# A change to a kernel

A Trainium2 kernel in Tile for eight cores. Each change is traced through the code before it is run; then its result is given, and at the end why.

## The inputs

From the reference program:

~~~python
kernel_name = 'mk_decoder_postln_d1_seqx_r8_d47cce'
~~~

The reference program's inputs, by name, type and shape, before any split over the cores:

~~~text
x: bfloat16 [16, 128, 256]
ctx_512: bfloat16 [16, 128, 64]
L0_xattn_Wq: bfloat16 [256, 256]
L0_xattn_Wkv_expand: bfloat16 [512, 64]
L0_xattn_Wout: bfloat16 [256, 256]
L0_ffn_gate_w: bfloat16 [256, 32]
L0_ffn_w_gate: bfloat16 [32, 256, 96]
L0_ffn_w_up: bfloat16 [32, 256, 96]
L0_ffn_w_down: bfloat16 [32, 96, 256]
~~~

## The kernel

This version passes the check below. Lines that stand in the diff are not repeated here, as marked.

~~~python
import ml_dtypes
import numpy as np
import concourse.bass as bass
from concourse import mybir
from concourse.masks import make_identity
BF = mybir.dt.bfloat16
F32 = mybir.dt.float32
ALU = mybir.AluOpType
ACTF = mybir.ActivationFunctionType
AX = mybir.AxisListType
PSUM = bass.MemoryType.PSUM
EPS = 1e-5
def input_shard_spec():
    return {
        "x": (("core_a", "core_b", "hbm"), None, None),
        "ctx_512": (("core_a", "core_b", "hbm"), None, None),
    }
def _token_of_partition():
    p = np.arange(128)
    return (p // 64) * 64 + 2 * (p % 32) + (p // 32) % 2
def _pack(parts):
    off, cols, n = {}, [], 0
    for k, v in parts.items():
        off[k] = (n, v.shape[1])
        n += v.shape[1]
        cols.append(v)
    return np.concatenate(cols, 1).astype(ml_dtypes.bfloat16), off
def _constants():
    tok = _token_of_partition()
    p = np.arange(128)
    vone = np.repeat(p[:, None] // 32 == np.arange(4)[None, :], 2, 1).astype(float)
    wrong = np.zeros((128, 2, 4, 2))
    for half in range(2):
        wrong[:, :, :, half] = (1e30 * (tok % 2 != half))[:, None, None]
    tri = np.zeros((128, 129))
    tri[:, :128] = tok[:, None] < tok[None, :]
    tri[:, 128] = 1.0
    sel = np.zeros((128, 4, 128))
    for g in range(4):
        sel[p % 32 == g, g] = 1.0
    eb = np.zeros((128, 8, 4, 32))
    for e in range(32):
        eb[e, e // 4, e % 4] = 1.0
    causal = np.where(p[None, :] > tok[:, None], -1e30, 0.0)
    turned = [np.stack([np.roll(v, -32 * d, axis=0) for d in range(4)], 1) for v in (causal, causal.T)]
    first = {
        "vone": vone,
        "wrong": wrong.reshape(128, -1),
        "turned": turned[0].reshape(128, -1),
        "turnedT": turned[1].reshape(128, -1),
    }
    second = {
        "sel": sel.reshape(128, -1),
        "tri": tri,
        "eb": eb.reshape(128, -1),
# ... lines 56 to 63 stand in the diff
    gw, wgate, wup, wdown = (ins["L0_ffn_" + k] for k in ("gate_w", "w_gate", "w_up", "w_down"))
    ENG = mybir.EngineType
    packs, hm_np = _constants()
    cdram = [nc.inline_tensor(p, name=f"cpack{i}") for i, (p, _) in enumerate(packs)]
    hdram = nc.inline_tensor(hm_np, name="hpack")
    pref = np.zeros((8, 2, 16), np.float32)
    for r in range(8):
        for b in range(2):
            pref[r, b, : 2 * r + b] = 1.0
    pdram = nc.inline_tensor(pref.reshape(8, 32), name="ppack")
    with (
        tc.sbuf_pool(name="const", bufs=1) as cp,
        tc.psum_pool(name="ps", bufs=1) as pp,
    ):
        uid = [0]
        def bank(k, shape, dtype=F32):
            uid[0] += 1
            return pp.tile(shape, dtype, name=f"ps{uid[0]}", offset=2048 * k)
        def sb(shape, dtype, name):
            return cp.tile(shape, dtype, name=name)
        xn = [sb([128, 256], BF, f"xn{b}") for b in range(2)]
        xp = [sb([128, 256], BF, f"xp{b}") for b in range(2)]
        xv = [sb([128, 4, 256], BF, f"xv{b}") for b in range(2)]
        cpk = [sb(list(p.shape), BF, f"cpk{i}") for i, (p, _) in enumerate(packs)]
        ctxs = sb([128, 2, 64], BF, "ctxs")
        wkvn = sb([128, 4, 64], BF, "wkvn")
        wqn = sb([128, 2, 256], BF, "wqn")
        won = sb([128, 2, 256], BF, "won")
        gws = sb([128, 2, 32], BF, "gws")
        hm = sb([128, 2], F32, "hm")
        ident_t = sb([128, 128], BF, "ident")
        ident = ident_t[:]
        nc.sync.dma_start(out=xn[0][:], in_=x[0])
# ... lines 97 to 123 stand in the diff
        nc.gpsimd.dma_start(
            out=prf[:].rearrange("e b t -> e (b t)"),
            in_=pdram[bass.ds(pid, 1), :].to_broadcast([32, 32]),
        )
        wgs = sb([128, 2, 3072], BF, "wgs")
        wus = sb([128, 2, 3072], BF, "wus")
        wds = sb([128, 8, 3, 256], BF, "wds")
        for q in range(2):
            e0 = q * 16
            for ws, wd in ((wgs, wgate), (wus, wup)):
                for c in range(2):
                    nc.sync.dma_start(
                        out=ws[:, c, e0 * 96 : e0 * 96 + 1536].rearrange("p (e i) -> p e i", i=96),
                        in_=wd[e0 : e0 + 16].rearrange("e (p c) i -> c p e i", c=2)[c],
                    )
        nc.sync.dma_start(
            out=wds[:].rearrange("p t k h -> p t (k h)"),
            in_=wdown[:, :, :].rearrange("e i h -> (e i h)").rearrange("(t p f) -> p t f", t=8, p=128),
        )
        def C(i, name, p=128):
            o, w = packs[i][1][name]
            return cpk[i][:p, o : o + w]
        turned = [C(0, n).rearrange("p (d k) -> p d k", d=4) for n in ("turned", "turnedT")]
        def add_mask(banks, which, order):
            for g in range(4):
# ... lines 149 to 155 stand in the diff
                        start=True,
                        stop=False,
                        tile_position=(m * 32, g * 32),
# ... lines 159 to 200 stand in the diff
                for d in range(4):
# ... lines 202 to 208 stand in the diff
                            start=True,
                            stop=True,
# ... lines 211 to 245 stand in the diff
                            start=True,
# ... lines 247 to 270 stand in the diff
        negm = [sb([128, 128], BF, f"negm{b}") for b in range(2)]
        for b in range(2):
            nc.gpsimd.memset(negm[b][:], 0.0)
# ... lines 274 to 335 stand in the diff
                        start=ic == 0,
# ... lines 337 to 428 stand in the diff
        mx = sb([128, 2, 8], F32, "mx")
        lm = sb([128, 2, 32], F32, "lm")
        wt_sb = sb([32, 2, 128], BF, "wtt")
        def router(b):
            k0 = 4 * b
# ... lines 434 to 482 stand in the diff
        h3 = [sb([128, 8, 3, 128], BF, f"h3_{b}") for b in range(2)]
        silu_n = [0]
        def experts_up(b):
            h2f = h2[b][:].rearrange("p t k f -> p (t k f)")
            for j in range(6):
                kg, ku = ((0, 1), (2, 3))[silu_n[0] % 2]
                silu_n[0] += 1
                pg = bank(kg, [128, 4, 128])
                pu = bank(ku, [128, 4, 128])
                for w, pt in ((wgs, pg), (wus, pu)):
# ... lines 493 to 507 stand in the diff
            with tc.collective(replica_groups=[list(range(8))], shared_outs=[call[:]], sems=1) as cc:
                (recv,) = cc.sems
                inc = cc.remote_dma_broadcast_einops(
# ... lines 511 to 548 stand in the diff
                    .unsqueeze(2)
                    .to_broadcast([128, 2, 3, 128]),
                    ALU.mult,
# ... lines 552 to 570 stand in the diff
                inc = cc.remote_dma_broadcast_einops(
                    every[:], mine[:], remote_sem=recv, repeat="R p f -> S p R f"
                )
                cc.wait_inc(recv, inc, acquire=[every[:]])
            for s in range(2):
# ... lines 576 to 596 stand in the diff
~~~

## The check

Each version is built for the chip and then run in the instruction-level simulator with its race detector on. The run must end, and the outputs must be finite and agree with the reference within bounds. A version can fail by a data race, a semaphore race, a deadlock, NaN or inf, wrong values, a read of memory that it has not written, or a refusal by the build. The simulator fills memory that was never written with NaN and refuses most reads of bytes that still belong to an earlier tile. Tile gives a tile its slot at its first write; tiles of one tag take their slots in the order in which the code first writes them, while other ready work may be reordered; a deadlock over slots is found when the kernel is built.

## Change 1, to the kernel above

~~~diff
--- before.py
+++ after.py
@@ -56,8 +56,17 @@
     }
     hm = (p[:, None] // 16 % 2 == np.arange(2)[None, :]).astype(np.float32)
     return [_pack(q) for q in (first, second)], hm
+class _InOrder:
+    def __init__(self, tc, engine):
+        self._tc, self._engine = tc, engine
+    def __getattr__(self, name):
+        call = getattr(self._engine, name)
+        def issue(*args, **kwargs):
+            return self._tc.keep_in_program_order(call(*args, **kwargs))
+        return issue
 def kernel(tc, ins, outs):
     nc = tc.nc
+    pe, act, dve = (_InOrder(tc, e) for e in (nc.tensor, nc.scalar, nc.vector))
     out = outs[0]
     x, ctx = ins["x"], ins["ctx_512"]
     wq, wkv, wo = ins["L0_xattn_Wq"], ins["L0_xattn_Wkv_expand"], ins["L0_xattn_Wout"]
@@ -97,27 +106,28 @@
         nc.scalar.preload_act_table_set("natural_log_exp_and_others")
         make_identity(nc, ident)
         nc.gpsimd.dma_start(out=hm[:], in_=hdram[:, :])
+        mhalf = sb([128, 1], F32, "mhalf")
+        nc.gpsimd.memset(mhalf[:], -0.5)
+        epst = sb([128, 1], F32, "epst")
+        nc.gpsimd.memset(epst[:], EPS)
         nc.sync.dma_start(out=xn[1][:], in_=x[1])
         nc.scalar.dma_start(out=ctxs[:], in_=ctx[:, :, :].rearrange("b s c -> s b c"))
         nc.scalar.dma_start(out=wkvn[:], in_=wkv[:, :].rearrange("(a p) c -> p a c", p=128))
-        def load_xv(b):
-            v = x[b].rearrange("(s j par) c -> j s (par c)", s=2, par=2)
+        nc.sync.dma_start(out=wqn[:], in_=wq[:, :].rearrange("(a p) c -> p a c", p=128))
+        nc.scalar.dma_start(out=won[:], in_=wo[:, :].rearrange("(a p) c -> p a c", p=128))
+        nc.sync.dma_start(out=cpk[0][:], in_=cdram[0][:, :])
+        for b in range(2):
             for m in range(4):
                 nc.sync.dma_start(
-                    out=xv[b][m * 32 : m * 32 + 32, :, :].rearrange("j (s p) c -> j s (p c)", s=2), in_=v
-                )
-        def load_xp(b, eng):
+                    out=xv[b][m * 32 : m * 32 + 32, :, :].rearrange("j (s p) c -> j s (p c)", s=2),
+                    in_=x[b].rearrange("(s j par) c -> j s (par c)", s=2, par=2),
+                )
             for s in range(2):
-                v = x[b, s * 64 : s * 64 + 64, :].rearrange("(i par) c -> par i c", par=2)
-                eng.dma_start(out=xp[b][s * 64 : s * 64 + 64, :], in_=v)
-        nc.sync.dma_start(out=cpk[0][:], in_=cdram[0][:, :])
-        load_xv(0)
-        load_xp(0, nc.gpsimd)
-        nc.sync.dma_start(out=wqn[:], in_=wq[:, :].rearrange("(a p) c -> p a c", p=128))
-        load_xv(1)
-        load_xp(1, nc.gpsimd)
+                nc.gpsimd.dma_start(
+                    out=xp[b][s * 64 : s * 64 + 64, :],
+                    in_=x[b, s * 64 : s * 64 + 64, :].rearrange("(i par) c -> par i c", par=2),
+                )
         nc.sync.dma_start(out=cpk[1][:], in_=cdram[1][:, :])
-        nc.sync.dma_start(out=won[:], in_=wo[:, :].rearrange("(a p) c -> p a c", p=128))
         nc.sync.dma_start(out=gws[:], in_=gw[:, :].rearrange("(p c) e -> p c e", c=2))
         pid = nc.gpsimd.partition_id()
         prf = sb([32, 2, 16], F32, "prf")
@@ -149,7 +159,7 @@
                 for r in order:
                     m = (r + g) % 4
                     rows = slice(m * 32, m * 32 + 32)
-                    nc.tensor.matmul(
+                    pe.matmul(
                         banks[r][g * 32 : g * 32 + 32].rearrange("p o h k -> p (o h) k"),
                         ident[rows, rows],
                         turned[which][rows, (g - m) % 4].unsqueeze(1).to_broadcast([32, 4, 128]),
@@ -159,42 +169,41 @@
                     )
         sel = C(1, "sel").rearrange("p (h k) -> p h k", h=4)
         eb = C(1, "eb", 32).rearrange("e (t f) -> e t f", t=8)
-        mhalf = sb([128, 1], F32, "mhalf")
-        nc.gpsimd.memset(mhalf[:], -0.5)
-        epst = sb([128, 1], F32, "epst")
-        nc.gpsimd.memset(epst[:], EPS)
         def layernorm(z, o, tag, on_act):
+            yield
             st = sb([128, 6], F32, "st" + tag)
-            nc.vector.bn_stats(st[:], z)
+            dve.bn_stats(st[:], z)
             ag = sb([128, 2], F32, "ag" + tag)
-            nc.vector.bn_aggr(ag[:], st[:])
+            dve.bn_aggr(ag[:], st[:])
             rs = sb([128, 1], F32, "rs" + tag)
+            yield
             if on_act:
                 ln = sb([128, 1], F32, "ln" + tag)
-                nc.scalar.activation(ln[:], ag[:, 1:2], ACTF.Ln, bias=epst[:])
-                last_exp.append(nc.scalar.activation(rs[:], ln[:], ACTF.Exp, scale=-0.5))
+                act.activation(ln[:], ag[:, 1:2], ACTF.Ln, bias=epst[:])
+                act.activation(rs[:], ln[:], ACTF.Exp, scale=-0.5)
             else:
                 ve = sb([128, 1], F32, "ve" + tag)
-                nc.vector.tensor_scalar(ve[:], ag[:, 1:2], EPS, None, ALU.add)
+                dve.tensor_scalar(ve[:], ag[:, 1:2], EPS, None, ALU.add)
                 nc.gpsimd.tensor_tensor(rs[:], ve[:], mhalf[:], ALU.pow)
-            nc.vector.tensor_scalar(o, z, ag[:, 0:1], rs[:], ALU.subtract, ALU.mult)
+            yield
+            dve.tensor_scalar(o, z, ag[:, 0:1], rs[:], ALU.subtract, ALU.mult)
         x1n = [None, None]
-        last_exp = []
         def tokens(g):
             return slice(g // 2 * 64 + g % 2, g // 2 * 64 + g % 2 + 63, 2)
         def self_attention(b):
             k0 = 4 * b
             pxt = bank(k0, [128, 2, 128], BF)
             for c in range(2):
-                nc.tensor.transpose(pxt[:, c, :], xn[b][:, c * 128 : c * 128 + 128], ident)
+                pe.transpose(pxt[:, c, :], xn[b][:, c * 128 : c * 128 + 128], ident)
             xT = sb([128, 2, 128], BF, f"xT{b}")
             for par in range(2):
-                nc.scalar.activation(
+                act.activation(
                     xT[:].rearrange("p c (i r) -> p c i r", r=2)[:, :, :, par],
                     pxt[:].rearrange("p c (i r) -> p c i r", r=2)[:, :, :, par],
                     ACTF.Copy,
                     scale=hm[:, par : par + 1],
                 )
+            yield
             s1 = bank(k0, [128, 4, 512])
             s1v = s1[:, :, 0:64].rearrange("p m (c j) -> p m c j", c=2)
             for c in range(2):
@@ -202,7 +211,7 @@
                     for g in range(4):
                         m = (g + d) % 4
                         v = xT[m * 32 : m * 32 + 32, c, tokens(g)]
-                        nc.tensor.matmul(
+                        pe.matmul(
                             s1[g * 32 : g * 32 + 32, m, c * 32 : c * 32 + 32],
                             v,
                             v,
@@ -211,35 +220,37 @@
                             tile_position=(m * 32, g * 32),
                         )
             m1 = sb([128, 4, 2], F32, f"m1{b}")
-            nc.vector.tensor_reduce(m1[:], s1v, AX.X, ALU.max)
+            dve.tensor_reduce(m1[:], s1v, AX.X, ALU.max)
+            yield
             s1s = sb([128, 2, 4, 32], F32, f"s1s{b}")
-            nc.vector.tensor_tensor(
+            dve.tensor_tensor(
                 s1s[:].rearrange("p c m j -> p m c j"),
                 s1v,
                 m1[:].unsqueeze(3).to_broadcast([128, 4, 2, 32]),
                 ALU.subtract,
             )
+            yield
             p1t = sb([128, 256], BF, f"p1t{b}")
-            last_exp.append(
-                nc.scalar.activation(p1t[:], s1s[:].rearrange("p c m j -> p (c m j)"), ACTF.Exp, scale=0.25)
-            )
+            act.activation(p1t[:], s1s[:].rearrange("p c m j -> p (c m j)"), ACTF.Exp, scale=0.25)
             ppt = bank(k0, [128, 2, 128], BF)
             for c in range(2):
-                nc.tensor.transpose(ppt[:, c, :], p1t[:, c * 128 : c * 128 + 128], ident)
+                pe.transpose(ppt[:, c, :], p1t[:, c * 128 : c * 128 + 128], ident)
+            yield
             pT = sb([128, 2, 128], BF, f"pT{b}")
-            nc.scalar.copy(pT[:], ppt[:])
+            act.copy(pT[:], ppt[:])
+            yield
             o1 = bank(k0, [128, 4, 512])
             den = o1[:, 1, 256:272].rearrange("p (m c h) -> p m c h", m=4, c=2)
-            nc.tensor.matmul(
+            pe.matmul(
                 den.rearrange("p m c h -> p (m c h)"), ident, C(0, "wrong"), start=True, stop=False
             )
             for c in range(2):
-                nc.tensor.matmul(den[:, :, c, :], pT[:, c, :], C(0, "vone"), start=False, stop=c == 1)
+                pe.matmul(den[:, :, c, :], pT[:, c, :], C(0, "vone"), start=False, stop=c == 1)
             for c in range(2):
                 for d in range(4):
                     for g in range(4):
                         m = (g + d) % 4
-                        nc.tensor.matmul(
+                        pe.matmul(
                             o1[g * 32 : g * 32 + 32, m, c * 32 : c * 32 + 32],
                             pT[m * 32 : m * 32 + 32, c, g * 32 : g * 32 + 32],
                             xv[b][m * 32 : m * 32 + 32, g, c * 128 + m * 32 : c * 128 + m * 32 + 32],
@@ -247,24 +258,26 @@
                             stop=True,
                             tile_position=(m * 32, g * 32),
                         )
+            yield
             r1 = sb([128, 4, 4], F32, f"r1{b}")
-            nc.vector.reciprocal(r1[:], den.rearrange("p m c h -> p m (c h)"))
+            dve.reciprocal(r1[:], den.rearrange("p m c h -> p m (c h)"))
             a1 = sb([128, 4, 4, 16], F32, f"a1{b}")
-            nc.vector.tensor_tensor(
+            dve.tensor_tensor(
                 a1[:],
                 o1[:, :, 0:64].rearrange("p m (q f) -> p m q f", q=4),
                 r1[:].unsqueeze(3).to_broadcast([128, 4, 4, 16]),
                 ALU.mult,
             )
             z1 = sb([128, 256], F32, f"z1{b}")
-            nc.vector.tensor_tensor(
+            dve.tensor_tensor(
                 z1[:].rearrange("p (c m f) -> p c m f", c=2, m=4),
                 a1[:].rearrange("p m (c h) f -> p c m (h f)", c=2),
                 xp[b][:].rearrange("p (c m f) -> p c m f", c=2, m=4),
                 ALU.add,
             )
             x1n[b] = sb([128, 256], BF, f"x1n{b}")
-            layernorm(z1[:], x1n[b][:], f"1{b}", True)
+            yield from layernorm(z1[:], x1n[b][:], f"1{b}", True)
+            yield
         kb = sb([128, 2, 2, 2, 128], BF, "kb")
         vaug = sb([128, 2, 16, 17], BF, "va")
         nc.gpsimd.memset(vaug[:, :, :, 16:17], 1.0)
@@ -274,62 +287,73 @@
         wqT = sb([128, 2, 256], BF, "wqT")
         woT = sb([128, 2, 256], BF, "woT")
         kvT = {}
-        def transposed_weight(wn, wt, k):
+        def weight_transposes(wn, k):
             pt = bank(k, [128, 2, 256], BF)
             for ic in range(2):
                 for oc in range(2):
-                    nc.tensor.transpose(
+                    pe.transpose(
                         pt[:, ic, oc * 128 : oc * 128 + 128], wn[:, oc, ic * 128 : ic * 128 + 128], ident
                     )
-            nc.scalar.copy(wt[:], pt[:])
-        def prep_kv_weights():
+            return pt
+        def prep():
             p0 = bank(4, [64, 2, 128], BF)
             for b in range(2):
-                nc.tensor.transpose(p0[:, b, :], ctxs[:, b, :], ident)
+                pe.transpose(p0[:, b, :], ctxs[:, b, :], ident)
             ctxT = sb([64, 256], BF, "ctxT")
-            nc.scalar.copy(ctxT[:], p0[:].rearrange("p b k -> p (b k)"))
+            act.copy(ctxT[:], p0[:].rearrange("p b k -> p (b k)"))
             p1 = bank(5, [64, 4, 128], BF)
             for a in range(4):
-                nc.tensor.transpose(p1[:, a, :], wkvn[:, a], ident)
+                pe.transpose(p1[:, a, :], wkvn[:, a], ident)
             wkvT = sb([64, 512], BF, "wkvT")
-            nc.scalar.copy(wkvT[:], p1[:].rearrange("p a f -> p (a f)"))
-            kvT["c"], kvT["w"] = ctxT, wkvT
-        def prep_kv():
-            ctxT, wkvT = kvT["c"], kvT["w"]
+            dve.tensor_copy(wkvT[:], p1[:].rearrange("p a f -> p (a f)"))
+            yield
             pk = bank(6, [128, 2, 256])
             for oc in range(2):
-                nc.tensor.matmul(
+                pe.matmul(
                     pk[:, oc, :], wkvT[:, oc * 128 : oc * 128 + 128], ctxT[:], start=True, stop=True
                 )
+            pv = bank(7, [128, 2, 256])
+            for b in range(2):
+                pe.matmul(
+                    pv[:, b, :], ctxT[:, b * 128 : b * 128 + 128], wkvT[:, 256:512], start=True, stop=True
+                )
+            yield
             for half in range(2):
-                nc.scalar.activation(
+                act.activation(
                     kb[:, :, half].rearrange("p o b k -> p o (b k)"),
                     pk[:],
                     ACTF.Copy,
                     scale=hm[:, half : half + 1],
                 )
-            pv = bank(7, [128, 2, 256])
-            for b in range(2):
-                nc.tensor.matmul(
-                    pv[:, b, :], ctxT[:, b * 128 : b * 128 + 128], wkvT[:, 256:512], start=True, stop=True
-                )
-            nc.scalar.copy(
+                yield
+            act.copy(
                 vaug[:, :, :, 0:16].rearrange("p b h c -> p (b h) c"),
                 pv[:].rearrange("p b (h c) -> p (b h) c", h=16),
             )
+            yield
+            ptq = weight_transposes(wqn, 4)
+            dve.tensor_copy(wqT[:], ptq[:])
+            yield
+            pto = weight_transposes(won, 5)
+            act.copy(woT[:], pto[:])
+            yield
         x2n = [None, None]
         x2T = [sb([128, 2, 128], BF, f"x2T{b}") for b in range(2)]
         def cross_attention(b):
             k0 = 4 * b
             px1 = bank(k0, [128, 2, 128], BF)
             for c in range(2):
-                nc.tensor.transpose(px1[:, c, :], x1n[b][:, c * 128 : c * 128 + 128], ident)
+                pe.transpose(px1[:, c, :], x1n[b][:, c * 128 : c * 128 + 128], ident)
             x1T = sb([128, 2, 128], BF, f"x1T{b}")
-            nc.scalar.copy(x1T[:], px1[:])
-            pq = bank(k0 + 1, [128, 2, 128])
+            act.copy(x1T[:], px1[:])
+            order = (1, 2, 3, 0)
+            s2 = {r: bank(k0 + r, [128, 2, 2, 128]) for r in (1, 2, 3)}
+            add_mask(s2, 0, (1, 2, 3))
+            yield
+            pq = bank(k0, [128, 2, 128])
             for oc in range(2):
                 for ic in range(2):
-                    nc.tensor.matmul(
+                    pe.matmul(
                         pq[:, oc, :],
                         wqT[:, ic, oc * 128 : oc * 128 + 128],
                         x1T[:, ic, :],
@@ -337,92 +361,112 @@
                         stop=ic == 1,
                     )
             qT = sb([128, 2, 128], BF, f"qT{b}")
-            nc.scalar.copy(qT[:], pq[:])
-            s2 = [bank(k0 + r, [128, 2, 2, 128]) for r in range(4)]
-            add_mask(s2, 0, (2, 3, 1, 0))
-            for oc in range(2):
-                for r in range(4):
-                    rows = slice(r * 32, r * 32 + 32)
-                    nc.tensor.matmul(
-                        s2[r][:, oc],
-                        qT[rows, oc, :],
-                        kb[rows, oc, :, b, :],
-                        start=False,
-                        stop=oc == 1,
-                        tile_position=(r * 32, 0),
-                    )
-            for r in range(4):
-                nc.vector.tensor_reduce(
+            act.copy(qT[:], pq[:])
+            yield
+            for rs in ((1, 2, 3), (0,)):
+                if rs == (0,):
+                    s2[0] = bank(k0, [128, 2, 2, 128])
+                    add_mask(s2, 0, rs)
+                for oc in range(2):
+                    for r in rs:
+                        rows = slice(r * 32, r * 32 + 32)
+                        pe.matmul(
+                            s2[r][:, oc],
+                            qT[rows, oc, :],
+                            kb[rows, oc, :, b, :],
+                            start=False,
+                            stop=oc == 1,
+                            tile_position=(r * 32, 0),
+                        )
+            yield
+            for r in order:
+                dve.tensor_reduce(
                     negm[b][:, r * 32 : r * 32 + 4].rearrange("p (o h) -> p o h", o=2),
                     s2[r][:],
                     AX.X,
                     ALU.max,
                     negate=True,
                 )
+                yield
+            s3 = {}
+            def masked_scores(rs):
+                for r in rs:
+                    s3[r] = bank(k0 + r, [128, 2, 2, 128])
+                add_mask(s3, 1, rs)
+                for j in range(4):
+                    for r in rs:
+                        rows = slice(r * 32, r * 32 + 32)
+                        pe.matmul(
+                            s3[r][:, j // 2, j % 2, :],
+                            kb[rows, j // 2, j % 2, b, :],
+                            qT[rows, j // 2, :],
+                            start=False,
+                            stop=False,
+                            tile_position=(r * 32, 0),
+                        )
+            def less_max(rs):
+                for j in range(4):
+                    for r in rs:
+                        rows = slice(r * 32, r * 32 + 32)
+                        pe.matmul(
+                            s3[r][:, j // 2, j % 2, :],
+                            sel[rows, j, :],
+                            nmT[rows, :],
+                            start=False,
+                            stop=j == 3,
+                            tile_position=(r * 32, 0),
+                        )
+            masked_scores((1, 2, 3))
+            yield
             pm = bank(k0, [128, 128], BF)
-            nc.tensor.transpose(pm[:], negm[b][:], ident)
+            pe.transpose(pm[:], negm[b][:], ident)
             nmT = sb([128, 128], BF, f"nmT{b}")
-            nc.vector.tensor_copy(nmT[:], pm[:])
-            s3 = [bank(k0 + r, [128, 2, 2, 128]) for r in range(4)]
-            order = (1, 2, 3, 0)
-            add_mask(s3, 1, order)
-            for j in range(4):
-                for r in order:
-                    rows = slice(r * 32, r * 32 + 32)
-                    nc.tensor.matmul(
-                        s3[r][:, j // 2, j % 2, :],
-                        kb[rows, j // 2, j % 2, b, :],
-                        qT[rows, j // 2, :],
-                        start=False,
-                        stop=False,
-                        tile_position=(r * 32, 0),
-                    )
-            for j in range(4):
-                for r in order:
-                    rows = slice(r * 32, r * 32 + 32)
-                    nc.tensor.matmul(
-                        s3[r][:, j // 2, j % 2, :],
-                        sel[rows, j, :],
-                        nmT[rows, :],
-                        start=False,
-                        stop=j == 3,
-                        tile_position=(r * 32, 0),
-                    )
+            dve.tensor_copy(nmT[:], pm[:])
+            yield
+            less_max((1, 2, 3))
+            masked_scores((0,))
+            less_max((0,))
+            yield
             o2 = bank(k0 + 1, [128, 16, 17])
             for r in order:
                 et = sb([128, 4, 128], BF, f"et{b}{r}")
-                last_exp.append(
-                    nc.scalar.activation(et[:], s3[r][:].rearrange("p o h q -> p (o h) q"), ACTF.Exp, scale=0.25)
-                )
+                act.activation(et[:], s3[r][:].rearrange("p o h q -> p (o h) q"), ACTF.Exp, scale=0.25)
                 for j in range(4):
                     head = j // 2 * 8 + 2 * r + j % 2
-                    nc.tensor.matmul(
+                    pe.matmul(
                         o2[:, head, :], et[:, j, :], vaug[:, b, head, :], start=True, stop=True
                     )
+                if r == 2:
+                    yield
+            yield
             r2 = sb([128, 16], F32, f"r2{b}")
-            nc.vector.reciprocal(r2[:], o2[:, :, 16])
+            dve.reciprocal(r2[:], o2[:, :, 16])
             a2 = sb([128, 16, 16], BF, f"a2{b}")
-            nc.vector.tensor_tensor(
+            dve.tensor_tensor(
                 a2[:], o2[:, :, 0:16], r2[:].unsqueeze(2).to_broadcast([128, 16, 16]), ALU.mult
             )
+            yield
             pa = bank(k0 + 2, [128, 2, 128], BF)
             a2f = a2[:].rearrange("p h c -> p (h c)")
             for c in range(2):
-                nc.tensor.transpose(pa[:, c, :], a2f[:, c * 128 : c * 128 + 128], ident)
+                pe.transpose(pa[:, c, :], a2f[:, c * 128 : c * 128 + 128], ident)
             aT = sb([128, 2, 128], BF, f"aT{b}")
-            nc.scalar.copy(aT[:], pa[:])
+            act.copy(aT[:], pa[:])
+            yield
             po = bank(k0 + 3, [128, 256])
             for c in range(2):
-                nc.tensor.matmul(po[:], aT[:, c, :], woT[:, c, :], start=c == 0, stop=c == 1)
+                pe.matmul(po[:], aT[:, c, :], woT[:, c, :], start=c == 0, stop=c == 1)
             z2 = sb([128, 256], F32, f"z2{b}")
-            nc.vector.tensor_tensor(z2[:], po[:], x1n[b][:], ALU.add)
+            dve.tensor_tensor(z2[:], po[:], x1n[b][:], ALU.add)
             x2 = sb([128, 256], BF, f"x2_{b}")
-            layernorm(z2[:], x2[:], f"2{b}", b == 0)
+            yield from layernorm(z2[:], x2[:], f"2{b}", b == 0)
             x2n[b] = x2
+            yield
             px2 = bank(k0 + 2, [128, 2, 128], BF)
             for c in range(2):
-                nc.tensor.transpose(px2[:, c, :], x2[:].rearrange("t (p c) -> t c p", c=2)[:, c, :], ident)
-            nc.scalar.copy(x2T[b][:], px2[:])
+                pe.transpose(px2[:, c, :], x2[:].rearrange("t (p c) -> t c p", c=2)[:, c, :], ident)
+            act.copy(x2T[b][:], px2[:])
+            yield
         cnt = sb([32, 2], F32, "cnt")
         pos = [None, None]
         ms = sb([128, 2, 32], BF, "ms")
@@ -434,49 +478,56 @@
             pb = bank(k0 + 3, [128, 512])
             pl = pb[:, 0:32]
             for c in range(2):
-                nc.tensor.matmul(pl, x2T[b][:, c, :], gws[:, c, :], start=c == 0, stop=c == 1)
+                pe.matmul(pl, x2T[b][:, c, :], gws[:, c, :], start=c == 0, stop=c == 1)
             lg = sb([128, 32], F32, f"lg{b}")
-            nc.vector.tensor_copy(lg[:], pl)
-            nc.vector.max(mx[:, b], lg[:])
+            dve.tensor_copy(lg[:], pl)
+            yield
+            dve.max(mx[:, b], lg[:])
+            yield
             rep = sb([128, 32], F32, f"rep{b}")
-            nc.vector.match_replace(rep[:], mx[:, b], lg[:], -3e38)
-            nc.vector.tensor_tensor(ms[:, b], rep[:], lg[:], ALU.not_equal)
+            dve.match_replace(rep[:], mx[:, b], lg[:], -3e38)
+            yield
+            dve.tensor_tensor(ms[:, b], rep[:], lg[:], ALU.not_equal)
+            yield
             pps = pb[0:32, 256:385]
-            nc.tensor.matmul(pps, ms[:, b], C(1, "tri"), start=True, stop=True)
-            nc.vector.tensor_copy(cnt[:, b : b + 1], pps[:, 128:129])
+            pe.matmul(pps, ms[:, b], C(1, "tri"), start=True, stop=True)
+            dve.tensor_copy(cnt[:, b : b + 1], pps[:, 128:129])
             pos[b] = sb([32, 128], F32, f"pos{b}")
-            nc.scalar.copy(pos[b][:], pps[:, 0:128])
-            nc.vector.tensor_scalar(lm[:, b], lg[:], mx[:, b, 0:1], None, ALU.subtract)
+            act.copy(pos[b][:], pps[:, 0:128])
+            dve.tensor_scalar(lm[:, b], lg[:], mx[:, b, 0:1], None, ALU.subtract)
+            yield
         def router_weights():
             th = sb([128, 2, 32], F32, "th")
-            after_exp(nc.scalar.activation(th[:], lm[:], ACTF.Tanh, scale=0.5))
+            act.activation(th[:], lm[:], ACTF.Tanh, scale=0.5)
+            yield
             dn = sb([128, 2, 32], F32, "dn")
-            nc.vector.tensor_scalar(dn[:], th[:], -1.0, 1.0, ALU.mult, ALU.add)
+            dve.tensor_scalar(dn[:], th[:], -1.0, 1.0, ALU.mult, ALU.add)
             rd = sb([128, 2, 32], F32, "rd")
-            nc.vector.reciprocal(rd[:], dn[:])
+            yield
+            dve.reciprocal(rd[:], dn[:])
+            yield
             ee = sb([128, 2, 32], F32, "ee")
-            nc.vector.scalar_tensor_tensor(ee[:], th[:], 1.0, rd[:], ALU.add, ALU.mult)
+            dve.scalar_tensor_tensor(ee[:], th[:], 1.0, rd[:], ALU.add, ALU.mult)
+            yield
             em = sb([128, 2, 32], F32, "em")
-            nc.vector.tensor_tensor(em[:], ee[:], ms[:], ALU.mult)
+            dve.tensor_tensor(em[:], ee[:], ms[:], ALU.mult)
+            yield
             es = sb([128, 2], F32, "es")
-            nc.vector.tensor_reduce(es[:], em[:], AX.X, ALU.add)
+            dve.tensor_reduce(es[:], em[:], AX.X, ALU.add)
+            yield
             er = sb([128, 2], F32, "er")
-            nc.vector.reciprocal(er[:], es[:])
+            dve.reciprocal(er[:], es[:])
+            yield
             wr = sb([128, 2, 32], BF, "wr")
-            nc.vector.tensor_tensor(
+            dve.tensor_tensor(
                 wr[:], em[:], er[:].unsqueeze(2).to_broadcast([128, 2, 32]), ALU.mult
             )
+            yield
             pw = bank(6, [32, 2, 128], BF)
             for b in range(2):
-                nc.tensor.transpose(pw[:, b, :], wr[:, b, :], ident)
-            nc.scalar.copy(wt_sb[:], pw[:])
-        def after_exp(i):
-            tc.add_manual_dep(
-                i.ins,
-                last_exp[-1].ins.name,
-                mybir.DependencyInfo(mybir.DependencyClass.NoSync, mybir.DependencyReason.DATA),
-                reason="one table switch",
-            )
+                pe.transpose(pw[:, b, :], wr[:, b, :], ident)
+            act.copy(wt_sb[:], pw[:])
+            yield
         def wslice(w, t, k, c):
             return w[:, c, t * 384 + k : t * 384 + k + 382 : 3]
         h2 = [sb([128, 8, 3, 128], BF, f"h2_{b}") for b in range(2)]
@@ -493,15 +544,15 @@
                     for a in range(4):
                         t, k = divmod(4 * j + a, 3)
                         for c in range(2):
-                            nc.tensor.matmul(
+                            pe.matmul(
                                 pt[:, a, :], wslice(w, t, k, c), x2T[b][:, c, :], start=c == 0, stop=c == 1
                             )
                 sg = sb([128, 512], BF, f"sg{b}{j}")
-                i = nc.scalar.activation(sg[:], pg[:].rearrange("p a f -> p (a f)"), ACTF.Silu)
-                after_exp(i)
-                nc.vector.tensor_tensor(
+                act.activation(sg[:], pg[:].rearrange("p a f -> p (a f)"), ACTF.Silu)
+                dve.tensor_tensor(
                     h2f[:, j * 512 : j * 512 + 512], sg[:], pu[:].rearrange("p a f -> p (a f)"), ALU.mult
                 )
+                yield
         wbs = sb([128, 8, 256], BF, "wbs")
         def exchange_counts():
             call = sb([32, 8, 2], F32, "call")
@@ -511,38 +562,42 @@
                     call[:], cnt[:], remote_sem=recv, repeat="R p f -> S p R f"
                 )
                 cc.wait_inc(recv, inc, acquire=[call[:]])
+            yield
             cm = sb([32, 2, 16], F32, "cm")
-            nc.vector.tensor_tensor(
+            dve.tensor_tensor(
                 cm[:],
                 call[:].rearrange("e r b -> e (r b)").unsqueeze(1).to_broadcast([32, 2, 16]),
                 prf[:],
                 ALU.mult,
             )
             base = sb([32, 2], F32, "base")
-            nc.vector.tensor_reduce(base[:], cm[:], AX.X, ALU.add)
+            dve.tensor_reduce(base[:], cm[:], AX.X, ALU.add)
             thr = sb([32, 2], F32, "thr")
-            nc.vector.tensor_scalar(thr[:], base[:], -1.0, 1024.0, ALU.mult, ALU.add)
+            dve.tensor_scalar(thr[:], base[:], -1.0, 1024.0, ALU.mult, ALU.add)
             wtf = sb([32, 2, 128], BF, "wtf")
             for b in range(2):
-                nc.vector.scalar_tensor_tensor(
+                dve.scalar_tensor_tensor(
                     wtf[:, b, :], pos[b][:, 0:128], thr[:, b : b + 1], wt_sb[:, b, :], ALU.is_lt, ALU.mult
                 )
+            yield
             for tt in range(4):
                 pwb = bank(4 + tt % 2, [128, 2, 256])
                 for a in range(2):
-                    nc.tensor.matmul(
+                    pe.matmul(
                         pwb[:, a, :],
                         eb[:, 2 * tt + a, :],
                         wtf[:].rearrange("e b s -> e (b s)"),
                         start=True,
                         stop=True,
                     )
-                nc.scalar.copy(wbs[:, 2 * tt : 2 * tt + 2, :], pwb[:])
+                act.copy(wbs[:, 2 * tt : 2 * tt + 2, :], pwb[:])
+                yield
         ov = out[:, :, :].rearrange("(r b) (s i par) c -> b s par i r c", b=2, s=2, par=2)
+        pys = [None, None]
         def experts_down(b):
-            py = bank(6 + b, [128, 256])
+            py = pys[b] = bank(6 + b, [128, 256])
             for tt in range(4):
-                nc.vector.tensor_tensor(
+                dve.tensor_tensor(
                     h3[b][:, 2 * tt : 2 * tt + 2],
                     h2[b][:, 2 * tt : 2 * tt + 2],
                     wbs[:, 2 * tt : 2 * tt + 2, b * 128 : b * 128 + 128]
@@ -552,19 +607,20 @@
                 )
                 for t in (2 * tt, 2 * tt + 1):
                     for k in range(3):
-                        nc.tensor.matmul(
+                        pe.matmul(
                             py[:],
                             h3[b][:, t, k, :],
                             wds[:, t, k, :],
                             start=t == 0 and k == 0,
                             stop=t == 7 and k == 2,
                         )
-            return py
-        def finish(b, py):
+                yield
+        def finish(b):
+            py = pys[b]
             mine = sb([128, 256], BF, f"mine{b}")
             z3 = sb([128, 256], F32, f"z3{b}")
-            nc.vector.tensor_tensor(z3[:], py[:], x2n[b][:], ALU.add)
-            layernorm(z3[:], mine[:], f"3{b}", False)
+            dve.tensor_tensor(z3[:], py[:], x2n[b][:], ALU.add)
+            yield from layernorm(z3[:], mine[:], f"3{b}", False)
             every = sb([128, 8, 256], BF, f"every{b}")
             with tc.collective(replica_groups=[list(range(8))], shared_outs=[every[:]], sems=1) as cc:
                 (recv,) = cc.sems
@@ -576,21 +632,25 @@
                 for par in range(2):
                     g = 2 * s + par
                     nc.sync.dma_start(out=ov[b, s, par], in_=every[g * 32 : g * 32 + 32])
-        self_attention(0)
-        prep_kv_weights()
-        prep_kv()
-        transposed_weight(wqn, wqT, 6)
-        self_attention(1)
-        transposed_weight(won, woT, 7)
-        cross_attention(0)
-        cross_attention(1)
-        router(0)
-        router(1)
-        router_weights()
-        experts_up(0)
-        exchange_counts()
-        experts_up(1)
-        py0 = experts_down(0)
-        py1 = experts_down(1)
-        finish(0, py0)
-        finish(1, py1)
+        work = {
+            "p": prep(),
+            "W": router_weights(),
+            "X": exchange_counts(),
+        }
+        for b in range(2):
+            work[f"s{b}"] = self_attention(b)
+            work[f"c{b}"] = cross_attention(b)
+            work[f"r{b}"] = router(b)
+            work[f"u{b}"] = experts_up(b)
+            work[f"d{b}"] = experts_down(b)
+            work[f"f{b}"] = finish(b)
+        def do(order):
+            for name in order.split():
+                next(work[name], None)
+        do("s0 p s1 s0 s0 p p s0 p p s0 s0 p p s0 s0 s1 s0 s0 s1 s1 c0 s1 c0 s1 s1 c0 c0 c0 c0 c0 c0 c0 s1 s1 s1")
+        do("c0 c1 c0 c1 c1 c1 c1 c0 c1 c0 c1 c0 c1 c0 c1 c0 c1 c0 c0 c1 c0 c1")
+        do("u0 c1 c1 r0 u0 c1 r0 c1 r0 c1 u0 r0 c1 c1 r0 u0 r1 r1 u0 r1 r1 u0 r1 X W u1 W W u1 W W W u1 W W u1")
+        do("W X u1 X u1 X d0 X d0 X d0 d0 d1 f0 f0 d1 f0 d1 f0 d1 f1 f1 f1 f1")
+        for name, g in work.items():
+            assert next(g, None) is None
+            assert g.gi_frame is None, name
~~~

### Trace

**Step 1. Hunks in order.**
- `_InOrder` wraps tensor, scalar and vector; each call through `pe`, `act`, `dve` goes to `tc.keep_in_program_order`.
- Loads: `mhalf` and `epst` move earlier, `wqn` and `won` move ahead of `cpk[0]`, `load_xv` and `load_xp` become inline loops.
- `add_mask` issues on `pe`.
- `layernorm`, `self_attention`, `prep`, `cross_attention`, `router`, `router_weights`, `experts_up`, `exchange_counts`, `experts_down` and `finish` become generators. `last_exp` and `after_exp` go.
- `prep` uses banks 4 to 7, with `ptq` on 4 and `pto` on 5.
- `cross_attention` splits `s2` and `s3` into r = 1,2,3 and r = 0; `pq` moves to bank k0.
- `pys` passes `py` from `experts_down` to `finish`.
- The tail becomes four `do(...)` strings, with a final check that each generator has ended.

**Step 2. Segments per generator.** Counting `yield`s, with three inside `layernorm`: `s` has 10, `p` 7, `c` 19, `r` 5, `W` 9, `u` 6, `X` 6, `d` 4. `f` has three yields and a fourth closing part. Do the strings supply enough? String one gives s0 10, p 7, s1 10, c0 9. String two gives c0 ten more (19) and c1 12. String three gives c1 7 (19), r0 5, r1 5, u0 6, X 1, W 8, u1 4. String four gives W 1, X 5, u1 2, d0 4, d1 4, f0 4, f1 4. The final `next(g, None)` exhausts what stands at its last yield, so `assert g.gi_frame is None` holds.

**Step 3. Moved loads and constants.** Is anything read before its load is written in the code? `mhalf`, `epst`, `wqn`, `won`, `xv`, `xp` and both packs are all issued before the first `do`. Their bytes have a writer under the same name. The rearranged slices equal the deleted helper's slices. This closes.

**Step 4. Banks in string one.** `bank(k, ...)` pins a new tile at `offset=2048 * k`, so two tiles on one bank must not have interleaved lives.
- s0#1 uses bank 0. p#1 uses 4 and 5 and reads both in the same segment. s1#1 takes bank 4 for `pxt` and consumes it at once.
- p#2 puts `pk` on 6 and `pv` on 7, read by p#3, p#4 and p#5. p#6 takes bank 4 and p#7 bank 5, both read at once.
- s1#2 then takes 4 to 7; every `prep` reader is earlier in the code.
- s0#6 takes `o1` on 0 to 3, last read in s0#7. c0#1 comes after s0#10, so `x1n[0]` exists and banks 0 to 3 are done with.

No interleaving here.

**Step 5. Cross attention, b = 0.** `px1` on bank 0 is copied to `x1T` in c0#1; `pq` replaces it in c0#2 and is read by `act.copy(qT[:], pq[:])`; `s2[0]` follows in c0#3. The four reductions c0#4 to c0#7 read `s2` in order 1,2,3,0. `s3[1..3]` come in c0#8, `pm` on bank 0 in c0#9, and `s3[0]` in c0#10 after `nmT` has read `pm`. `o2` goes on bank 1: its first matmul follows the `Exp` that is the last reader of `s3[1]`. `pa` on bank 2 follows the r = 2 `Exp`, and `po` on bank 3 follows the r = 3 `Exp`. Each old tile's last access precedes the new tile's first write.

One doubt is the mask for `(0,)`: its four matmuls come from row tiles 0 to 3 into bank 0, back to back. They write different quadrants g. The Trainium skill's PSUM page reports the collision between row tiles per bank and quadrant. The next matmul, row tile 0 into all quadrants, follows the mask from row tile 3 into quadrant 3; that same pair is in the old order `(2, 3, 1, 0)`, whose last mask is r = 0 as well. A small residue stays open.

**Step 6. String two.** c0#10 to c0#19 stay on banks 0 to 3, c1#1 to c1#12 on banks 4 to 7. s1#10 came before c1#1, so `x1n[1]` is written. No crossing.

**Step 7. String three, from its start: u0 c1 c1 r0 u0 c1 r0 c1 r0 c1 u0 r0 c1 c1 r0.**
- u0#1: `silu_n` is 0, so `kg, ku = (0, 1)`. `s3[0]` and `o2` were last read in c0#12 and c0#13. Clear.
- r0#1: `k0 = 4 * b` gives 0, and `pb = bank(k0 + 3, [128, 512])` is all of bank 3. `pe.matmul(pl, ...)` writes columns 0:32 and `dve.tensor_copy(lg[:], pl)` reads them. Then it yields.
- u0#2: `silu_n` is 1, so `kg, ku = (2, 3)`. `pu = bank(ku, [128, 4, 128])` is 2048 bytes, all of bank 3, and `pe.matmul(pt[:, a, :], ...)` writes it.
- r0#2, r0#3, r0#4: max, match_replace, `ms`.
- r0#5: `pps = pb[0:32, 256:385]`, then `pe.matmul(pps, ms[:, b], C(1, "tri"), ...)`, and reads of `pps` into `cnt` and `pos[0]`.

Is `pb` finished when `pu` is first written? No: `pps` is a view of the same tile `pb`, with a write and two reads in r0#5, four router segments later.

**Step 8. What follows.** A tile is released after all its accessors, so `pb` leaves bank 3 only after the `pps` matmul and its copies. `pu` needs bank 3 at its first matmul, so that matmul waits for `pb`'s release. Both matmuls are issued through `pe`, which keeps program order: u0#2's matmul stands before r0#5's. The `pps` matmul therefore waits for the `pu` matmul, and the `pu` matmul waits for the `pps` matmul. Without the order wrapper a scheduler might have moved `pps` forward; the wrapper removes that way out. The old tail ran `router(0)` wholly before `experts_up(0)`, so it had no such cycle.

**Step 9. The rest, briefly.** u0#4 and u0#6 take (2, 3) again after or around r0#5: u0#3 comes before r0#5 on banks 0 and 1, and u0#4 after it, so only u0#2 is caught. r1 uses bank 7, after c1#15's `po`. `pw` in W#9 uses bank 6 after c1's last use. `cnt` has both columns before X#1, since r1#5 precedes X. W#9 writes `wt_sb` before X#2 reads it. d0#1 reads `wbs` 0:2 after X#3, and d0#2 to d0#4 follow X#4 to X#6. `py` on 6 and 7 comes after `pw` and `pb` of r1.

**Step 10. Forecast.** The cycle on bank 3 between `pb` and u0#2's `pu` is fixed by the program order of one engine, so it stands on every schedule, and a deadlock over slots is found at build, before any data are computed. The row-tile doubt of step 5 is only possible and would be met later. A deadlock is expected first. The remaining uncertainty is whether the builder treats the clash by another route.

Verdict before the run: it deadlocks (chance of passing: 5 in 100).

### Result

The version deadlocked.

~~~text
concourse.bass_interp.DeadlockException: Deadlock detected!
Tile ps47_734 (needed by I-743, InstMatmult from kernel.py::65) is waiting for a slot of tag 'offset=6144 bytes=2048 bufs=1 align_bytes=32' of pool 'ps' (bufs=1); all of that tag's slots are held by ps45_728.
If the tiles on a line above must be live at the same time, raise bufs= for their tag or give some of them another tag.
If tiles on the same bytes must be live at the same time, give one of them other bytes, for example with offset= or a larger ring window.
Core 0, ins I-744, InstMatmult from kernel.py::65 deadlocked waiting for instruction I-743, InstMatmult from kernel.py::65 to start in instruction I-744
Core 0, ins I-745, InstMatmult from kernel.py::65 deadlocked waiting for instruction I-744, InstMatmult from kernel.py::65 to start in instruction I-745
~~~

## Trying a fix

Steps 7 and 8 of the trace found this fault. `ps45_728` is `pb` of `router(0)`, `ps47_734` is `pu` of the second `u0` segment, and offset 6144 is bank 3. A repair must end the logits' tile after `lg` is copied; a second tile for `pps` does this without changing the interleaving.

~~~diff
--- before.py
+++ after.py
@@ -490,4 +490,5 @@
             dve.tensor_tensor(ms[:, b], rep[:], lg[:], ALU.not_equal)
             yield
+            pb = bank(k0 + 3, [128, 512])
             pps = pb[0:32, 256:385]
             pe.matmul(pps, ms[:, b], C(1, "tri"), start=True, stop=True)
~~~

Bank 3 now passes from the logits' tile to `pu`, from `pu` to the tile of `pps`, and then to the `pu` of the fourth `u0` segment. Each tile's last read is issued before the next tile's first write, so program order and releases agree. `pps` has `start=True` and reads nothing of the old tile. Every other bank tile that lives across a `yield` was recounted without a clash. A later race or ordering fault, hidden by the deadlock, is the remaining risk. Chance of passing: 85 in 100.

The patched version passed the check.

The run confirms that ending the logits' tile after `lg` is copied clears the deadlock. It says nothing of the row-tile doubt of step 5 on a chip, where the patched version was not run. The patch cures the fault and keeps the interleaving; it gives up only that the second tile must wait for bank 3's `pu` reader. Moving the second `u0` segment behind the fifth `r0` would also do, at the cost of that overlap, so ending the logits' tile early is one repair and not, as the try says, a must. The third `u0` of the string would have to move as well, because a generator yields its segments in order and the `u0` left in front of the fifth `r0` would otherwise run the second segment.

## Why change 1 failed

The deciding rule is in the note on the check and in the message: a tile gets its slot at its first write, and only once the slot's holder has been released. The order that makes this a cycle comes from the code, where the `do` string places the writes and `pe` fixes them.

On a chip. The build stops while the instructions are being ordered, so no program exists and nothing reaches a chip.

The trace in hindsight. The forecast was right, and steps 7 and 8 decided it. The segment counts of step 2 hold when recounted, and the second `u0` segment does use banks (2, 3).

Step 8 inferred what `keep_in_program_order` does, since its body is not printed; the chain I-743, I-744, I-745 fits that reading. Its remark that the scheduler could otherwise move `pps` forward was not run. The row-tile doubt of step 5 was not reached by the failing build. Its mask lines stay in the patched version, whose pass in the simulator settles nothing about the chip.

To carry over. When whole phases are split into generators and interleaved under a fixed engine order, list for each pinned PSUM bank the first write and the last access of every tile, views such as `pps` of `pb` included. Where another tile's first write on that bank falls between them, check whether the later access must wait for that write, through the engine's order or through data: if it must, the two wait for each other. The same holds for any tag whose slots are all held, if every holder has such a later access.
